# A change to a kernel

A Trainium2 kernel in raw Bass. Each change is traced through the code before it is run; then its result is given, and at the end why.

## The inputs

From the reference program:

~~~python
kernel_name = 'mk_adaln_d1_jaxref_r8_7e6d00'
_drawn_inputs = setup_inputs
def setup_inputs(seed: int=0):
    np.random.seed(seed)
    _w = jnp.asarray
    def _L0_attn_setup():
        import jax, jax.numpy as jnp
        import numpy as np
        B, S, D = (8, 256, 128)
        EPS = 1e-07
        def _loc_weights(steps):
            idx = jnp.arange(steps)
            location = jnp.abs(idx[None, :] - idx[:, None]).astype(jnp.float32)
            lw = 1.0 / (location + EPS) * (location != 0).astype(jnp.float32)
            return lw
        key = jax.random.key(seed)
        kx, kw = jax.random.split(key)
        x = jax.random.normal(kx, (B, S, D), dtype=jnp.float32)
        limit = float(np.sqrt(6.0 / (D + D)))
        W = jax.random.uniform(kw, (D, D), dtype=jnp.float32, minval=-limit, maxval=limit)
        b = jnp.zeros((D,), dtype=jnp.float32)
        return {'x': x, 'W': W, 'b': b}
    _L0_attn_in = _L0_attn_setup()
    def _L0_ffn_setup():
        import jax, jax.numpy as jnp
        import numpy as np
        D_MODEL, D_FF, N_EXPERTS, TOP_K = (128, 512, 8, 2)
        BATCH, SEQ = (2, 256)
        key = jax.random.key(seed)
        ks = jax.random.split(key, 10)
        s = 0.02
        return {'x': jax.random.normal(ks[0], (BATCH, SEQ, D_MODEL), jnp.float32), 'Wg': jax.random.normal(ks[1], (D_MODEL, N_EXPERTS), jnp.float32) * s, 'W1': jax.random.normal(ks[2], (N_EXPERTS, D_MODEL, D_FF), jnp.float32) * s, 'b1': jnp.zeros((N_EXPERTS, D_FF), jnp.float32), 'W2': jax.random.normal(ks[3], (N_EXPERTS, D_FF, D_MODEL), jnp.float32) * s, 'b2': jnp.zeros((N_EXPERTS, D_MODEL), jnp.float32), 'Ws1': jax.random.normal(ks[4], (D_MODEL, D_FF), jnp.float32) * s, 'bs1': jnp.zeros((D_FF,), jnp.float32), 'Ws2': jax.random.normal(ks[5], (D_FF, D_MODEL), jnp.float32) * s, 'bs2': jnp.zeros((D_MODEL,), jnp.float32)}
    _L0_ffn_in = _L0_ffn_setup()
    _L0_c = _w((lambda *s: np.random.randn(*s).astype(np.float32) * 0.05)(8, 128))
    _L0_wmod = _w((lambda *s: np.random.randn(*s).astype(np.float32) * 0.05)(128, 6 * 128) * 128 ** (-0.5))
    _d = {'L0_attn_x': _L0_attn_in['x'], 'L0_attn_W': _L0_attn_in['W'], 'L0_attn_b': _L0_attn_in['b'], 'L0_ffn_Wg': _L0_ffn_in['Wg'], 'L0_ffn_W1': _L0_ffn_in['W1'], 'L0_ffn_b1': _L0_ffn_in['b1'], 'L0_ffn_W2': _L0_ffn_in['W2'], 'L0_ffn_b2': _L0_ffn_in['b2'], 'L0_ffn_Ws1': _L0_ffn_in['Ws1'], 'L0_ffn_bs1': _L0_ffn_in['bs1'], 'L0_ffn_Ws2': _L0_ffn_in['Ws2'], 'L0_ffn_bs2': _L0_ffn_in['bs2'], 'L0_c': _L0_c, 'L0_wmod': _L0_wmod}
    _x0 = _d['L0_attn_x']
    _d['L0_attn_x'] = jax.random.normal(jax.random.fold_in(jax.random.key(seed), 1), (8, 1024, 128), dtype=_x0.dtype)
    del _x0
    return _d
def setup_inputs(seed=0):
    import zlib
    import numpy as np
    out = dict(_drawn_inputs(seed))
    spreads = {'L0_attn_b': (0.0, 0.8),
     'L0_ffn_b1': (0.0, 0.8),
     'L0_ffn_b2': (0.0, 0.462),
     'L0_ffn_bs1': (0.0, 0.8),
     'L0_ffn_bs2': (0.0, 0.336)}
    factors = {'L0_attn_W': 8.0,
     'L0_ffn_Wg': 2.872,
     'L0_ffn_W1': 5.207,
     'L0_ffn_W2': 4.073,
     'L0_ffn_Ws1': 3.706,
     'L0_ffn_Ws2': 2.849}
    for name, (base, spread) in spreads.items():
        noise = np.random.default_rng([zlib.crc32(name.encode()), seed]).standard_normal(out[name].shape)
        drawn = base * np.exp(spread * noise) if base else spread * noise
        out[name] = jnp.asarray(drawn.astype(out[name].dtype))
    for name, factor in factors.items():
        out[name] = (out[name] * factor).astype(out[name].dtype)
    return out
~~~

## The kernel

This version passes the check below. Parts that the changes do not touch are left out, as marked.

~~~python
from contextlib import ExitStack
import numpy as np
import concourse.bass as bass
from concourse import mybir
F32 = mybir.dt.float32
F32R = mybir.dt.float32r
I32 = mybir.dt.int32
U32 = mybir.dt.uint32
ALU = mybir.AluOpType
ACT = mybir.ActivationFunctionType
AX = mybir.AxisListType
P = 128
B, S, D = 8, 1024, 128
G = S // P
# ... lines 15 to 20 left out
ROW = D + 2
# ... lines 22 to 34 left out
AHEAD = 2 + (B - 2) // 2
# ... lines 36 to 38 left out
        self.eng, self.sem, self.start, self.n = eng, sem, start, 0
    def __call__(self, ins, wait=True):
# ... lines 41 to 46 left out
def adaln_moe(nc, x, c_t, wmod, w_att, b_att, wg, packs, out):
    with ExitStack() as ctx:
# ... lines 49 to 52 left out
        def sem(name):
            return ctx.enter_context(nc.semaphore(name))
# ... lines 55 to 58 left out
        before = sb("before", [P, P])
        ones = sb("ones", [P, P])
        lw = sb("lw", [P, (2 * G - 1) * P])
# ... lines 62 to 80 left out
        lw_mask = h2_t[:, 0:(2 * G - 1) * P]
# ... lines 82 to 89 left out
        xhat2 = sb("xhat2", [P, G, D])
        half_sign = xhat2
# ... lines 92 to 101 left out
        row_1 = sb("row_1", [P, G, ROW])
        row_2 = sb("row_2", [P, G, ROW])
        last_1 = work[:, 4 * S:4 * S + G * ROW].rearrange("p (g r) -> p g r", g=G)
        last_2 = work[:, 4 * S + G * ROW:4 * S + 2 * G * ROW].rearrange("p (g r) -> p g r", g=G)
# ... lines 106 to 117 left out
        slot = sb("slot", [P, 2, G], I32)
        last_slot = sb("last_slot", [P, 2, G], I32)
# ... lines 120 to 137 left out
        tile_x = [lw[:, i * K * ROW:(i + 1) * K * ROW].rearrange("p (k r) -> p k r", k=K) for i in range(RING)]
# ... lines 139 to 145 left out
        value = ps("value", [P, 3, 512])
        misc = ps("misc", [P, 512])
        yacc = [value[:, 0, :], value[:, 1, :], misc[:, :]]
        xt_ps = value[:, 2, :]
        def value_at(s):
            return value[:, s // 3, (s % 3) * (D + 1):(s % 3) * (D + 1) + D]
        cond_loaded = sem("cond_loaded")
        small_loaded = sem("small_loaded")
        x_in = [sem(f"x_in{i}") for i in range(3)]
        shared_loaded = sem("shared_loaded")
        const_ready = sem("const_ready")
# ... lines 157 to 162 stand in the diff
        silu_exp = sem("silu_exp")
        silu_ready = sem("silu_ready")
        col_ps_ready = sem("col_ps_ready")
        col_ready = sem("col_ready")
        mod_ps_ready = sem("mod_ps_ready")
        mod_evac = sem("mod_evac")
        mod_step = sem("mod_step")
        ln1_step = sem("ln1_step")
        ln1_moments = sem("ln1_moments")
        ln1_pool_step = sem("ln1_pool_step")
        ln1_rstd = sem("ln1_rstd")
# ... lines 174 to 189 left out
        exp_done = sem("exp_done")
        prob_ready = sem("prob_ready")
        value_step = sem("value_step")
        value_used = sem("value_used")
        att_step = sem("att_step")
        rden_ready = sem("rden_ready")
        ln2_step = sem("ln2_step")
        ln2_moments = sem("ln2_moments")
        ln2_pool_step = sem("ln2_pool_step")
        ln2_rstd = sem("ln2_rstd")
        ln2_xhat = sem("ln2_xhat")
# ... lines 201 to 206 stand in the diff
        logits_ps_ready = sem("logits_ps_ready")
        logits_ready = sem("logits_ready")
        route_step = sem("route_step")
        chosen_ready = sem("chosen_ready")
        gap_ready = sem("gap_ready")
        gap_exp = sem("gap_exp")
        rank_ps_ready = sem("rank_ps_ready")
        rank_used = sem("rank_used")
        carried = sem("carried")
        slots_ready = sem("slots_ready")
        scattered = sem("scattered")
# ... lines 218 to 248 left out
        z_front = [[xhat[:, :, :].rearrange("p g d -> p (g d)"), xhat2[:, :, :].rearrange("p g d -> p (g d)")],
                   [r[:, :, :].rearrange("p g r -> p (g r)")[:, 0:G * D] for r in (row_1, row_2)]]
        block = ctx.enter_context(nc.Block())
        def wait(eng, on, count):
            if not isinstance(count, int) or count > 0:
                eng.wait_ge(on, count)
        def exists(b):
            return not isinstance(b, int) or 0 <= b < B
# ... lines 257 to 264 left out
        def wait_alone(eng, *waits):
            for on, v in waits:
                if not isinstance(v, int) or v > 0:
                    eng.wait_ge(on, v)
                    eng.sem_inc(places_passed, 1)
# ... lines 270 to 316 left out
                    load_results(b + 1, half)
            for half in range(2):
                store(B - 1, half)
            sp.wait_ge(stored, 16 * (SHARED_TILES - FRONT))
        @block.gpsimd
        def _(pool):
            def rstd_1(b0, b1):
                pool.wait_ge(ln1_moments, b1)
                rs = rstd[:, b0 * G:b1 * G]
                nc.gpsimd.tensor_scalar(rs, moments[:, b0 * G:b1 * G, 1], EPS_LN, None, ALU.add).then_inc(ln1_pool_step, b1 - b0)
# ... lines 327 to 332 stand in the diff
            step(nc.gpsimd.memset(before[:, :], 1.0), wait=False)
            step(nc.gpsimd.memset(pad_rows[:, :, :], 0.0))
            step(nc.gpsimd.affine_select(out=ident[:, :], in_=ident[:, :], compare_op=ALU.not_equal, fill=1.0,
                                         base=0, pattern=[[-1, P]], channel_multiplier=1), wait=False)
            step(nc.gpsimd.affine_select(out=offdiag[:, :], in_=offdiag[:, :], compare_op=ALU.not_equal, fill=0.0,
                                         base=0, pattern=[[-1, P]], channel_multiplier=1), wait=False)
            step(nc.gpsimd.affine_select(out=before[:, :], in_=before[:, :], compare_op=ALU.is_gt, fill=0.0,
# ... lines 340 to 347 stand in the diff
            step(nc.gpsimd.memset(earlier[:, 0, :], 0.0), wait=False)
            step(nc.gpsimd.iota(expert_no[:, :, :], pattern=[[0, G], [1, E]], base=0, channel_multiplier=0,
                                allow_small_or_imprecise_dtypes=True), wait=False)
            step(nc.gpsimd.iota(token_no[:, :], pattern=[[1, G]], base=0, channel_multiplier=G,
                                allow_small_or_imprecise_dtypes=True), wait=False)
            step(nc.gpsimd.iota(region_at[:, :], pattern=[[REGION, E]], base=0, channel_multiplier=0,
                                allow_small_or_imprecise_dtypes=True), wait=False)
            step(nc.gpsimd.iota(tile_no[:, :, :], pattern=[[1, ROW_TILES], [0, E]], base=0, channel_multiplier=0,
                                allow_small_or_imprecise_dtypes=True), wait=False)
            step(nc.gpsimd.iota(pad_rows[:, :, D:D + 1].bitcast(I32), pattern=[[0, K]], base=NOWHERE, channel_multiplier=0))
            nc.gpsimd.tensor_copy(carry[0:1, :], region_at[0:1, :]).then_inc(const_ready, 1)
            def modulation(b0, b1, start):
                pool.wait_ge(mod_evac, 2 * b1)
                step = Chain(pool, mod_step, start)
                for at in (0, 2):
                    shift_, scale = (mod[:, b0:b1, at + i, :] for i in range(2))
                    gate = att_gate[:, b0:b1, :] if at == 0 else mod[:, b0:b1, 4, :]
                    sz = half_sign[:, b0:b1, :]
                    step(nc.gpsimd.tensor_scalar(scale, scale, 1.0, None, ALU.add), wait=False)
                    step(nc.gpsimd.tensor_scalar(sz, gate, 0.0, -0.5, ALU.is_ge, ALU.add))
                    step(nc.gpsimd.tensor_tensor(gate, gate, sz, ALU.mult))
                    step(nc.gpsimd.tensor_scalar(gate, gate, 0.125, 4.0, ALU.max, ALU.mult))
                    step(nc.gpsimd.tensor_tensor(gate, gate, sz, ALU.mult))
                    if at == 0:
                        step(nc.gpsimd.tensor_tensor(scale, scale, gate, ALU.mult), wait=False)
                        step(nc.gpsimd.tensor_tensor(shift_, shift_, gate, ALU.mult))
                return start + step.n
            def gate_rows(b, par):
# ... lines 376 to 379 left out
                shift_ = mod[:, bass.ds(b, 1), 0, :].to_broadcast([P, G, D])
                nc.gpsimd.tensor_tensor(h, xhat[:, :, :], scale, ALU.mult).then_inc(gate_step, 1)
                pool.wait_ge(gate_step, b + 1)
                nc.gpsimd.tensor_tensor(h, h, shift_, ALU.add).then_inc(gated, 1)
            def rstd_2(b):
                wait_alone(pool, (ln2_moments, b + 1))
                nc.gpsimd.tensor_scalar(rstd2[:, :], moments2[:, :, 1], EPS_LN, None, ALU.add).then_inc(ln2_pool_step, 1)
                pool.wait_ge(ln2_pool_step, b + 1)
                nc.gpsimd.tensor_tensor(rstd2[:, :], rstd2[:, :], minus_half[:, 0:G], ALU.pow).then_inc(ln2_rstd, 1)
            def expert_rows(b):
                pool.wait_ge(ln2_xhat, b + 1)
                pool.wait_ge(h2t_ps_ready, 2 * b + 2)
                wait(pool, scattered, 16 * 2 * G * b)
                wait(pool, second_rows, b)
                scale = mod[:, bass.ds(b, 1), 3, :].to_broadcast([P, G, D])
                shift_ = mod[:, bass.ds(b, 1), 2, :].to_broadcast([P, G, D])
# ... lines 396 to 406 stand in the diff
            def batch(b, par):
# ... lines 408 to 415 stand in the diff
                    rstd_2(b - 1)
                if isinstance(b, int) and b == 1:
                    rstd_1(AHEAD, B)
                if exists(b - 2):
                    scatter(b - 2)
            rstd_1(1, 2)
            done = modulation(0, 1, 0)
            gate_rows(0, 0)
            done = modulation(1, 2, done)
            batches(pool, batch)
# ... lines 426 to 432 stand in the diff
                    nc.gpsimd.indirect_dma_start(rows_z[:, :], bass.IndirectOffsetOnAxis(ap=tags[par][:, k, 0:1].bitcast(I32), axis=0),
                                                 tile_y[par][:, k, :], None, bounds_check=Z_ROWS - 1, oob_is_err=False).then_inc(y_sent[par], 16)
            with pool.Fori(0, ROW_TILES // RING) as i:
                for par in range(RING):
                    send(RING * i + par, par)
            for par in range(RING):
                pool.wait_ge(y_sent[par], 16 * K * (ROW_TILES // RING))
            pool.wait_ge(y_evac, FRONT)
            def load_front(b, par):
                for k in range(2):
                    nc.gpsimd.dma_start(z_front[par][k], z_v[k, bass.ds(b, 1), :, :].rearrange("b p n -> (b p) n")).then_inc(front_loaded[par], 16)
            def combine_front(b, i, par):
# ... lines 445 to 449 left out
                step(nc.gpsimd.tensor_tensor(z0, z0, z1, ALU.add))
                step(nc.gpsimd.tensor_tensor(z0, z0, gate, ALU.mult))
                step(nc.gpsimd.tensor_tensor(r, r, z0, ALU.add), wait=False)
# ... lines 453 to 458 left out
                for par in range(2):
                    combine_front(2 * i + par, i, par)
                    load_front(2 * i + par + 2, par)
            for par in range(2):
                combine_front(FRONT // 2 - 2 + par, FRONT // 4 - 1, par)
            pool.wait_ge(front_stored, 16 * (FRONT // 2))
        @block.scalar
        def _(act):
            act.dma_start(c_sb[:, :], c_t).then_inc(cond_loaded, 16)
            act.dma_start(wmod_sb[:, :], wmod).then_inc(cond_loaded, 16)
# ... lines 469 to 474 stand in the diff
                for n in range(n0, n1):
                    act.wait_ge(mod_ps_ready, n + 1)
                    if n % 2 == 0:
                        nc.scalar.activation(att_gate[:, n // 2, :], value[:, n % 3, 2 * D:3 * D], ACT.Copy)
                        nc.scalar.activation(mod[:, n // 2, 0:2, :].rearrange("p m d -> p (m d)"),
                                             value[:, n % 3, 0:2 * D], ACT.Copy).then_inc(mod_evac, 1)
                    else:
                        nc.scalar.activation(mod[:, n // 2, 2:5, :].rearrange("p m d -> p (m d)"),
                                             value[:, n % 3, 0:3 * D], ACT.Copy).then_inc(mod_evac, 1)
            def normalise(b):
                act.wait_ge(ln1_ready, b + 1)
                wait(act, ht_ps_ready, 2 * b)
                wait_alone(act, (gated, b))
                for g in range(G):
                    at = b * G + g
                    ins = nc.scalar.activation(xhat[:, g, :], res[:, bass.ds(at, 1), :].rearrange("p o d -> p (o d)"), ACT.Identity,
                                               scale=rstd[:, bass.ds(at, 1)], bias=shift[:, bass.ds(at, 1)])
                ins.then_inc(ln1_xhat, 1)
            def transposed(b, par, half, bank=misc[:, :]):
                wait_alone(act, (ht_ps_ready, 2 * b + half + 1))
                at = slice(half * 512, half * 512 + 512)
                nc.scalar.activation(h_f[half], bank, ACT.Identity,
                                     scale=mod_col[:, 2, bass.ds(b, 1)], bias=mod_col[:, 0, bass.ds(b, 1)]).then_inc(ht_ready, 1)
                act.wait_ge(ht_ready, 2 * b + half + 1)
                nc.scalar.activation(h_hi[par][:, at], h_f[half], ACT.Copy).then_inc(h_hi_ready, 1)
# ... lines 500 to 503 left out
            def weights(b, t):
                act.wait_ge(score_used, G * b + t + 1)
                nc.scalar.activation(prob[:, t % 4, :], prob[:, t % 4, :], ACT.Tanh).then_inc(tanh_done, 1)
                act.wait_ge(tanh_done, G * b + t + 1)
                nc.scalar.activation(prob[:, t % 4, :], prob[:, t % 4, :], ACT.Exp).then_inc(exp_done, 1)
            def second_copy(b):
                act.wait_ge(ln2_h, b + 1)
                nc.scalar.activation(row_2[:, :, 0:D], row_1[:, :, 0:D], ACT.Copy).then_inc(second_rows, 1)
            def stage_h2t(b, half, bank=misc[:, :]):
                wait(act, logits_ps_ready, b)
                wait(act, h2t_kept, b)
                wait_alone(act, (h2t_ps_ready, 2 * b + half + 1))
                nc.scalar.activation(h2_ts[:, half * 512:half * 512 + 512], bank, ACT.Identity,
                                     scale=mod_col[:, 3, bass.ds(b, 1)], bias=mod_col[:, 1, bass.ds(b, 1)]).then_inc(h2t_staged, 1)
            def keep_h2t(b):
                wait_alone(act, (h2t_staged, 2 * b + 2))
                nc.scalar.activation(h2_t[:, bass.ds(b * S, S)], h2_ts[:, :], ACT.Copy).then_inc(h2t_kept, 1)
            def gap_exponent(b):
# ... lines 522 to 545 stand in the diff
                weights(b, 3)
                if exists(b + 1):
                    queries(b + 1, 1 - par, 1)
                weights(b, 4)
                if exists(b - 2):
                    second_copy(b - 2)
                weights(b, 5)
                if exists(b - 1):
                    stage_h2t(b - 1, 0)
                weights(b, 6)
                if exists(b - 1):
                    stage_h2t(b - 1, 1)
                weights(b, 7)
                if exists(b - 1):
                    keep_h2t(b - 1)
                if exists(b + 2):
                    normalise(b + 2)
            normalise(0)
# ... lines 564 to 568 left out
            modulation(0, 2)
            for half in range(2):
                queries(0, 0, half, score[:, 2 + half, :])
            modulation(2, 4)
            batches(act, batch)
            def split_x(n, src):
                act.wait_ge(up_ready, C * n)
                nc.scalar.activation(xt_hi, src, ACT.Copy).then_inc(x_hi_ready, 1)
            def split_w(w):
                nc.scalar.activation(w1_hi, w[:, 0:F], ACT.Copy).then_inc(w_hi_ready, 1)
            def relu(n, w, par):
                for c in range(C):
                    act.wait_ge(up_ready, C * n + c + 1)
                    nc.scalar.activation(hidden[par][:, c, :], score[:, c, :], ACT.Relu,
                                         bias=w[:, B1_AT + c:B1_AT + c + 1]).then_inc(hidden_ready, 1)
            def shared_rows(n):
                return h2_t[:, n * TILE:(n + 1) * TILE]
            act.wait_ge(shared_loaded, 16)
            split_w(w_shared)
            nc.scalar.activation(xt_hi, shared_rows(0), ACT.Copy).then_inc(x_hi_ready, 1)
# ... lines 589 to 596 stand in the diff
            split_x(2, shared_rows(2))
            keep_h2t(B - 1)
            relu(2, w_shared, 0)
            gap_exponent(B - 1)
            for n in range(3, FRONT):
                split_x(n, shared_rows(n))
                relu(n, w_shared, n % 2)
            def prepare(j, i, par):
                act.wait_ge(w_loaded[par], 16 * (i + 1))
                act.wait_ge(up_ready, C * (FRONT + j))
                split_w(w_exp[par])
                act.wait_ge(xt_ps_ready, j + 1)
                split_x(FRONT + j, xt_ps)
# ... lines 610 to 628 left out
            split_x(FRONT + ROW_TILES, shared_rows(FRONT))
# ... lines 630 to 635 left out
        def _(dve):
            def moments_of(b, st, mom, chain, done, rows):
                step = Chain(dve, chain, b)
                wait_alone(dve, rows, (done, b))
# ... lines 640 to 645 left out
                ins.then_inc(done, 1)
# ... lines 647 to 649 left out
            def shift_1(b0, b1):
                dve.wait_ge(ln1_rstd, b1)
                nc.vector.scalar_tensor_tensor(out=shift[:, b0 * G:b1 * G], in0=moments[:, b0 * G:b1 * G, 0], scalar=-1.0,
                                               in1=rstd[:, b0 * G:b1 * G], op0=ALU.mult, op1=ALU.mult).then_inc(ln1_ready, b1 - b0)
            def moments_2(b):
                moments_of(b, stats2, moments2, ln2_step, ln2_moments, (value_used, b + 1))
            moments_1(0)
            step = Chain(dve, silu_step, 0)
            dve.wait_ge(silu_exp, 1)
            step(nc.vector.tensor_scalar(silu[:, :], silu[:, :], 1.0, None, ALU.add))
            step(nc.vector.reciprocal(silu[:, :], silu[:, :]))
            step(nc.vector.tensor_tensor(silu[:, :], silu[:, :], c_sb[:, :], ALU.mult))
            nc.vector.tensor_copy(silu_b[:, :, :], silu[:, :].rearrange("p (b o) -> p b o", o=1).to_broadcast([P, B, P])).then_inc(silu_ready, 1)
            dve.wait_ge(col_ps_ready, 1)
            nc.vector.tensor_copy(mod_col[:, 0:2, :].rearrange("p m b -> p (m b)"), misc[:, 0:2 * B])
            nc.vector.tensor_scalar(mod_col[:, 2:4, :].rearrange("p m b -> p (m b)"), misc[:, 2 * B:4 * B], 1.0, None, ALU.add).then_inc(col_ready, 1)
# ... lines 666 to 673 stand in the diff
                lw_chain(nc.vector.reciprocal(lw[:, at], lw[:, at]))
                lw_chain(nc.vector.scalar_tensor_tensor(out=lw[:, at], in0=lw_mask[:, at], scalar=0.0, in1=lw[:, at], op0=ALU.not_equal, op1=ALU.mult))
            def split_h(b, par, half):
                at = slice(half * 512, half * 512 + 512)
                dve.wait_ge(h_hi_ready, 2 * b + half + 1)
                nc.vector.tensor_tensor(h_lo[par][:, at], h_f[half], h_hi[par][:, at].bitcast(F32), ALU.subtract).then_inc(h_split, 1)
            def split_q(b, par, half, bank=misc[:, :]):
                at = slice(half * 512, half * 512 + 512)
                dve.wait_ge(q_hi_ready, 2 * b + half + 1)
                nc.vector.scalar_tensor_tensor(out=q_lo[par][:, at], in0=bank, scalar=batt_sb[:, 0:1], in1=q_hi[par][:, at].bitcast(F32),
                                               op0=ALU.add, op1=ALU.subtract).then_inc(qt_ready, 1)
            half_w = lw[:, (G - 1) * P:(G - 1) * P + S // 2], lw[:, (G - 1) * P + S // 2:(G - 1) * P + S]
            lw_chain(nc.vector.reciprocal(half_w[0], half_w[0]))
# ... lines 687 to 690 left out
            lw_chain(nc.vector.reciprocal(half_w[1], half_w[1]))
# ... lines 692 to 694 left out
            lw_chain(nc.vector.scalar_tensor_tensor(out=lw[:, at], in0=lw_mask[:, at], scalar=0.0, in1=lw[:, at], op0=ALU.not_equal, op1=ALU.mult))
            dve.wait_ge(const_ready, 1)
            nc.vector.memset(den[:, :], 0.0)
            shift_1(1, 2)
            def normalise_2(b):
                dve.wait_ge(ln2_rstd, b + 1)
                wait(dve, ln2_h, b)
                for g in range(G):
                    ins = nc.vector.tensor_scalar(xhat2[:, g, :], res[:, bass.ds(b * G + g, 1), :].rearrange("p o d -> p (o d)"),
                                                  moments2[:, g, 0:1], rstd2[:, g:g + 1], ALU.subtract, ALU.mult)
                ins.then_inc(ln2_xhat, 1)
            def weigh(b, t):
                if isinstance(b, int) and b == 0 and t > 0:
# ... lines 708 to 711 left out
                nc.vector.tensor_tensor(prob[:, t % 4, :].rearrange("p (h n) -> p h n", h=2), score[:, 2 * (t % 2):2 * (t % 2) + 2, :],
                                        lw[:, at:at + S].rearrange("p (h n) -> p h n", h=2), ALU.mult).then_inc(score_used, 1)
            def clear_diagonal(b, t):
                dve.wait_ge(exp_done, G * b + t + 1)
                own = prob[:, t % 4, t * P:(t + 1) * P]
                nc.vector.tensor_tensor(own, own, offdiag[:, :], ALU.mult).then_inc(prob_ready, 1)
            def attend(b):
                dve.wait_ge(value_step, G * b + G)
                step = Chain(dve, att_step, b)
                for i in range(3):
                    n = min(3, G - 3 * i)
                    col = value[:, i, 0:n * (D + 1)].rearrange("p (s d) -> p s d", d=D + 1)[:, :, D]
                    ins = nc.vector.tensor_scalar(den[:, 3 * i:3 * i + n], col, EPS_ATT, None, ALU.add)
# ... lines 725 to 727 left out
                for s in range(G):
                    r = res[:, bass.ds(b * G + s, 1), :].rearrange("p o d -> p (o d)")
                    ins = nc.vector.scalar_tensor_tensor(out=r, in0=value_at(s), scalar=rden[:, s:s + 1], in1=r, op0=ALU.mult, op1=ALU.add)
                ins.then_inc(value_used, 1)
            def choose(b):
# ... lines 733 to 748 left out
                step(nc.vector.tensor_tensor(chosen[:, :, :], hot_1[:, :, :], hot_2[:, :, :], ALU.add))
                wait(dve, rank_ps_ready, b)
                for g in range(G):
                    ins = nc.vector.tensor_tensor(earlier[:, g + 1, :], earlier[:, g, :], chosen[:, g, :], ALU.add)
# ... lines 753 to 756 left out
            def take_ranks(b):
                dve.wait_ge(rank_ps_ready, b + 1)
                rank = misc[:, 0:E].rearrange("p (o e) -> p o e", o=1).to_broadcast([P, G, E])
                nc.vector.tensor_tensor(place[:, :, :], earlier[:, 0:G, :], rank, ALU.add).then_inc(rank_used, 1)
                nc.vector.tensor_tensor(carry[:, :], carry[:, :], earlier[:, G, :], ALU.add).then_inc(carried, 1)
            def assign(b, both_rows=(row_1, row_2), slot=slot):
                first_rows, other_rows = both_rows
# ... lines 764 to 766 left out
                step(nc.vector.tensor_tensor(hot_1[:, :, :], hot_1[:, :, :], place[:, :, :], ALU.mult), wait=False)
                step(nc.vector.tensor_tensor(hot_2[:, :, :], hot_2[:, :, :], place[:, :, :], ALU.mult))
                step(nc.vector.tensor_reduce(slot_f[:, 0, :], hot_1[:, :, :], AX.X, ALU.add), wait=False)
                step(nc.vector.tensor_reduce(slot_f[:, 1, :], hot_2[:, :, :], AX.X, ALU.add))
                dve.wait_ge(gap_exp, b + 1)
                step(nc.vector.tensor_scalar(gap_1[:, :], gap_e[:, :], 1.0, None, ALU.add))
                step(nc.vector.reciprocal(w_first[:, :], gap_1[:, :]))
                step(nc.vector.tensor_tensor(w_second[:, :], w_first[:, :], gap_e[:, :], ALU.mult))
                dve.wait_ge(ln2_h, b + 1)
                step(nc.vector.tensor_copy(slot[:, :, :], slot_f[:, :, :]), wait=False)
# ... lines 777 to 779 left out
                step(nc.vector.tensor_scalar(other_rows[:, :, D].bitcast(I32), token_no[:, :], float(T), None, ALU.add))
                nc.vector.tensor_scalar(token_no[:, :], token_no[:, :], float(S), None, ALU.add).then_inc(slots_ready, 1)
                dve.wait_ge(slots_ready, b + 1)
                assert CHOOSE + step.n == ROUTE, step.n
            def split_x(n, src):
                dve.wait_ge(x_hi_ready, n + 1)
                nc.vector.tensor_tensor(xt_lo, src, xt_hi.bitcast(F32), ALU.subtract).then_inc(x_split, 1)
# ... lines 787 to 789 left out
            def batch(b, par):
                weigh(b, 0)
                if isinstance(b, int) and b == 0:
                    moments_1(2)
                if isinstance(b, int) and b == 1:
                    moments_1(AHEAD)
                weigh(b, 1)
                if exists(b - 2):
                    take_ranks(b - 2)
                if exists(b - 1):
# ... lines 800 to 802 left out
                if exists(b + 1):
# ... lines 804 to 806 left out
                if exists(b + 1):
                    split_h(b + 1, 1 - par, 1)
                    split_q(b + 1, 1 - par, 0)
                if exists(b - 1):
                    moments_2(b - 1)
                if isinstance(b, int) and b == 0:
                    moments_1(3)
                if isinstance(b, int) and b == 1:
                    moments_1(AHEAD + 1)
                clear_diagonal(b, 2)
                weigh(b, 4)
                if exists(b + 1):
                    split_q(b + 1, 1 - par, 1)
                clear_diagonal(b, 3)
                if exists(b - 1):
                    normalise_2(b - 1)
                if isinstance(b, int) and b == 0:
                    moments_1(4)
                if isinstance(b, int) and b == 1:
                    moments_1(AHEAD + 2)
                weigh(b, 5)
# ... lines 828 to 839 stand in the diff
                    clear_diagonal(b, G - 1)
                    split_w(w_shared, 0)
                    split_x(0, shared_rows(0))
                if exists(b - 1):
                    choose(b - 1)
                if exists(b + 1):
                    clear_diagonal(b, G - 1)
            def shared_rows(n):
                return h2_t[:, n * TILE:(n + 1) * TILE]
            def last_rows():
                dve.wait_ge(ln2_xhat, B)
                dve.wait_ge(h2t_ps_ready, 2 * B)
                dve.wait_ge(score_ready, G * B)
                step = Chain(dve, last_step, 0)
                scale = mod[:, B - 1:B, 3, :].to_broadcast([P, G, D])
# ... lines 855 to 865 stand in the diff
                par, half = n % 2, n % 2
                dve.wait_ge(down_ready, n + 1)
                step = Chain(dve, y_step, 2 * n)
                bias = w_shared[:, B2_AT:PACK].rearrange("p (o d) -> p o d", o=1).to_broadcast([P, K, D])
                step(nc.vector.tensor_tensor(tile_y[par][:, :, :], yacc[par].rearrange("p (k d) -> p k d", k=K), bias, ALU.add))
                gate = mod[:, n // 2:n // 2 + 1, 4, :].to_broadcast([P, K, D])
# ... lines 872 to 878 stand in the diff
            choose(B - 1)
            shared(1)
            split_x(3, shared_rows(3))
            take_ranks(B - 1)
            assign(B - 1, (last_1, last_2), last_slot)
            shared(2)
            split_x(4, shared_rows(4))
            shared(3)
            dve.wait_ge(total_ps_ready, 1)
            step = Chain(dve, table_step, 0)
            step(nc.vector.tensor_tensor(count[:, :], misc[:, 0:E], region_at[:, :], ALU.subtract))
            step(nc.vector.tensor_scalar(count_i[:, :], count[:, :], float(TILE - 1), None, ALU.add))
# ... lines 891 to 893 left out
            for e in range(1, E):
                step(nc.vector.tensor_tensor(ends[:, e:e + 1], ends[:, e - 1:e], tiles_f[:, e:e + 1], ALU.add))
            split_x(5, shared_rows(5))
# ... lines 897 to 899 left out
            step(nc.vector.tensor_reduce(tile_e[:, :], past[:, :, :], AX.X, ALU.add))
            step(nc.vector.tensor_tensor(past[:, :, :], past[:, :, :], tiles_b, ALU.mult))
            step(nc.vector.tensor_reduce(tile_s[:, :], past[:, :, :], AX.X, ALU.add))
            step(nc.vector.tensor_tensor(tile_s[:, :], tile_no[:, :, 0], tile_s[:, :], ALU.subtract))
            step(nc.vector.tensor_scalar(tile_u[:, :], tile_e[:, :], float(E), -float(TILE), ALU.is_lt, ALU.mult))
            step(nc.vector.tensor_tensor(tile_s[:, :], tile_s[:, :], tile_u[:, :], ALU.mult))
            step(nc.vector.scalar_tensor_tensor(out=tile_r[:, :], in0=tile_e[:, :], scalar=float(REGION), in1=tile_s[:, :],
                                                op0=ALU.mult, op1=ALU.subtract))
            step(nc.vector.tensor_copy(table_r[:, :], tile_r[:, :]), wait=False)
            step(nc.vector.tensor_scalar(table_e[:, :], tile_e[:, :], float(E - 1), None, ALU.min))
            nc.vector.tensor_tensor(pad_at[:, :], count[:, :], region_at[:, :], ALU.add).then_inc(table_ready, 1)
            for n in range(4, FRONT):
                if 5 < n + 1 < FRONT:
                    split_x(n + 1, shared_rows(n + 1))
                shared(n)
            def prepare(j, par):
                split_w(w_exp[par], 1 + j)
                split_x(FRONT + j, xt_ps)
            def expert(i, par, first=False, last=False):
# ... lines 919 to 921 left out
                else:
                    split_w(w_shared, 1 + ROW_TILES)
                    split_x(FRONT + ROW_TILES, shared_rows(FRONT))
# ... lines 925 to 929 left out
                nc.vector.tensor_tensor(tile_y[par][:, :, :], yacc[par].rearrange("p (k d) -> p k d", k=K), bias, ALU.add).then_inc(y_evac, 1)
                dve.wait_ge(tagged, j + 1)
                dve.wait_ge(y_evac, FRONT + j + 1)
                for k in range(K):
                    ins = nc.vector.tensor_scalar(tile_y[par][:, k, :], tile_y[par][:, k, :], tags[par][:, k, 1:2], None, ALU.mult)
# ... lines 935 to 945 left out
            def evacuate(b, half, last=False):
# ... lines 947 to 954 left out
                nc.vector.tensor_tensor(tile_y[half][:, :, :], yacc[half].rearrange("p (k d) -> p k d", k=K), bias, ALU.add).then_inc(y_evac, 1)
            def finish(b, half):
# ... lines 957 to 960 left out
                for k in range(2):
                    step(nc.vector.tensor_tensor(y, y, z_half[half][k].rearrange("p (k d) -> p k d", k=K), ALU.add))
                gate = mod[:, bass.ds(b, 1), 4, :].to_broadcast([P, K, D])
                step(nc.vector.tensor_tensor(y, y, gate, ALU.mult))
                r = res[:, bass.ds(b * G + K * half, K), :]
                nc.vector.tensor_tensor(r, r, y, ALU.add).then_inc(fin_ready, 1)
# ... lines 967 to 978 left out
        def _(pe):
# ... lines 980 to 984 left out
            def modulation(n0, n1):
                for n in range(n0, n1):
                    if n >= 3:
                        pe.wait_ge(mod_evac, n - 2)
                    half = (n % 2) * (MOD // 2)
                    nc.tensor.matmul(value[:, n % 3, 0:MOD // 2], silu_b[:, n // 2, :], wmod_sb[:, half:half + MOD // 2],
                                     start=True, stop=True).then_inc(mod_ps_ready, 1)
# ... lines 992 to 996 left out
            def transpose_h(b, half, bank=misc):
                pe.wait_ge(ln1_xhat, b + 1)
                if half and bank is misc:
                    pe.wait_ge(ht_ready, 2 * b + 1)
                if exists(b - 3):
                    pe.wait_ge(rank_used if half else logits_ready, b - 2)
                misc_rows(xhat, half, bank).then_inc(ht_ps_ready, 1)
# ... lines 1004 to 1008 left out
            def queries(b, par, half, bank=misc):
                pe.wait_ge(h_split, 2 * b + 1 + half)
                if bank is misc:
# ... lines 1012 to 1033 left out
            def transpose_h2(b, half, bank=misc):
                pe.wait_ge(ln2_xhat, b + 1)
                if half and bank is misc:
                    pe.wait_ge(h2t_staged, 2 * b + 1)
                misc_rows(xhat2, half, bank).then_inc(h2t_ps_ready, 1)
            def gate_logits(b):
                pe.wait_ge(h2t_staged, 2 * b + 2)
                for g in range(G):
                    ins = nc.tensor.matmul(misc[:, g * E:(g + 1) * E], h2_ts[:, g * P:(g + 1) * P], wg_sb[:, :], start=True, stop=True)
                ins.then_inc(logits_ps_ready, 1)
            def ranks(b):
                pe.wait_ge(chosen_ready, b + 1)
                nc.tensor.matmul(misc[:, 0:E], before[:, :], earlier[:, G, :], start=True, stop=False)
                nc.tensor.matmul(misc[:, 0:E], ones[:, :], carry[:, :], start=False, stop=True).then_inc(rank_ps_ready, 1)
            def batch(b, par):
# ... lines 1049 to 1058 stand in the diff
                if exists(b - 2):
                    if exists(b + 1):
                        pe.wait_ge(ht_ready, 2 * b + 3)
                    ranks(b - 2)
# ... lines 1063 to 1072 stand in the diff
                if exists(b + 1):
                    queries(b + 1, 1 - par, 0)
                scores(b, par, 4)
                values(b, par, 1)
                if exists(b + 1):
                    queries(b + 1, 1 - par, 1)
                scores(b, par, 5)
                values(b, par, 2)
                scores(b, par, 6)
                values(b, par, 3)
                if exists(b - 1):
                    if exists(b + 1):
# ... lines 1085 to 1090 left out
                if exists(b - 1):
                    transpose_h2(b - 1, 1)
                values(b, par, 5)
                if exists(b - 1):
# ... lines 1095 to 1097 left out
            modulation(0, 4)
# ... lines 1099 to 1198 left out
~~~

## The check

Each version is built for the chip and then run in the instruction-level simulator with its race detector on. The run must end, and the outputs must be finite and agree with the reference within bounds. A version can fail by a data race, a semaphore race, a deadlock, NaN or inf, wrong values, a read of memory that it has not written, or a refusal by the build. The simulator fills memory that was never written with NaN and refuses most reads of bytes that still belong to an earlier tile.

## Change 1, to the kernel above

~~~diff
--- before.py
+++ after.py
@@ -157,6 +157,7 @@
         const_step = sem("const_step")
         places_passed = sem("places_passed")
         distance_ready = sem("distance_ready")
+        distance_abs = sem("distance_abs")
         silu_step = sem("silu_step")
         lw_step = sem("lw_step")
         last_step = sem("last_step")
@@ -201,6 +202,7 @@
         ln2_mod_step = sem("ln2_mod_step")
         ln2_h = sem("ln2_h")
         second_rows = sem("second_rows")
+        last_second = sem("last_second")
         h2t_ps_ready = sem("h2t_ps_ready")
         h2t_staged = sem("h2t_staged")
         h2t_kept = sem("h2t_kept")
@@ -327,6 +329,8 @@
                 pool.wait_ge(ln1_pool_step, b1)
                 nc.gpsimd.tensor_tensor(rs, rs, minus_half[:, 0:(b1 - b0) * G], ALU.pow).then_inc(ln1_rstd, b1 - b0)
             step = Chain(pool, const_step, 0)
+            nc.gpsimd.iota(lw_mask[:, :].rearrange("p (g q) -> p g q", q=P), pattern=[[1, 2 * G - 1], [G, P]],
+                           base=-(G - 1), channel_multiplier=-G, allow_small_or_imprecise_dtypes=True).then_inc(distance_ready, 1)
             step(nc.gpsimd.memset(minus_half[:, :], -0.5), wait=False)
             step(nc.gpsimd.memset(ident[:, :], 0.0), wait=False)
             step(nc.gpsimd.memset(offdiag[:, :], 1.0), wait=False)
@@ -340,8 +344,6 @@
                                          base=0, pattern=[[1, P]], channel_multiplier=-1), wait=False)
             step(nc.gpsimd.memset(ones[:, :], 1.0), wait=False)
             step(nc.gpsimd.memset(h_ones[:, :, :, D:D + 1], 1.0), wait=False)
-            nc.gpsimd.iota(lw_mask[:, :].rearrange("p (g q) -> p g q", q=P), pattern=[[1, 2 * G - 1], [G, P]],
-                           base=-(G - 1), channel_multiplier=-G, allow_small_or_imprecise_dtypes=True).then_inc(distance_ready, 1)
             pool.wait_ge(const_step, step.now())
             rstd_1(0, 1)
             step(nc.gpsimd.memset(carry[:, :], 0.0), wait=False)
@@ -396,11 +398,11 @@
                 nc.gpsimd.tensor_tensor(xhat2[:, :, :], xhat2[:, :, :], scale, ALU.mult).then_inc(ln2_mod_step, 1)
                 pool.wait_ge(ln2_mod_step, b + 1)
                 nc.gpsimd.tensor_tensor(row_1[:, :, 0:D], xhat2[:, :, :], shift_, ALU.add).then_inc(ln2_h, 1)
-            def scatter(b, both_rows=(row_1, row_2), slot=slot):
+            def scatter(b, both_rows=(row_1, row_2), slot=slot, second=second_rows):
                 wait_alone(pool, (slots_ready, b + 1))
                 for k, rows in enumerate(both_rows):
                     if k == 1:
-                        wait_alone(pool, (second_rows, b + 1))
+                        wait_alone(pool, (second, 1 if second is last_second else b + 1))
                     for g in range(G):
                         nc.gpsimd.indirect_dma_start(rows_x[:, :], bass.IndirectOffsetOnAxis(ap=slot[:, k, g:g + 1], axis=0),
                                                      rows[:, g, :], None).then_inc(scattered, 16)
@@ -408,8 +410,8 @@
                 if exists(b + 1):
                     gate_rows(b + 1, 1 - par)
                 if isinstance(b, int) and b == 0:
+                    modulation(2, B, done)
                     rstd_1(2, AHEAD)
-                    modulation(2, B, done)
                 if exists(b - 2):
                     expert_rows(b - 2)
                 if exists(b - 1):
@@ -426,7 +428,7 @@
             expert_rows(B - 2)
             rstd_2(B - 1)
             scatter(B - 2)
-            scatter(B - 1, (last_1, last_2), last_slot)
+            scatter(B - 1, (last_1, last_2), last_slot, last_second)
             def send(j, par):
                 wait_alone(pool, (y_ready, j + 1))
                 for k in range(K):
@@ -469,6 +471,8 @@
             act.dma_start(watt_sb[:, :], w_att).then_inc(small_loaded, 16)
             act.dma_start(batt_sb[:, :], b_att).then_inc(small_loaded, 16)
             act.dma_start(wg_sb[:, :], wg).then_inc(small_loaded, 16)
+            act.wait_ge(distance_ready, 1)
+            nc.scalar.activation(lw[:, :], lw_mask[:, :], ACT.Abs).then_inc(distance_abs, 1)
             act.wait_ge(cond_loaded, 32)
             nc.scalar.activation(silu[:, :], c_sb[:, :], ACT.Exp, scale=-1.0).then_inc(silu_exp, 1)
             def modulation(n0, n1):
@@ -522,24 +526,21 @@
                 act.wait_ge(gap_ready, b + 1)
                 nc.scalar.activation(gap_e[:, :], gap[:, :], ACT.Exp).then_inc(gap_exp, 1)
             def batch(b, par):
+                if exists(b + 1) and not (isinstance(b, int) and b == 0):
+                    transposed(b + 1, 1 - par, 0)
+                weights(b, 0)
                 if isinstance(b, int) and b == 0:
-                    weights(b, 0)
-                    normalise(1)
-                    transposed(1, 1, 0)
                     modulation(4, 7)
-                elif exists(b + 1):
-                    transposed(b + 1, 1 - par, 0)
-                if not (isinstance(b, int) and b == 0):
-                    weights(b, 0)
                 if exists(b - 2):
                     gap_exponent(b - 2)
                 weights(b, 1)
                 if isinstance(b, int) and b == 0:
                     modulation(7, 10)
+                    normalise(1)
+                    transposed(1, 1, 0)
+                    modulation(10, 2 * B)
                 if exists(b + 1):
                     transposed(b + 1, 1 - par, 1)
-                if isinstance(b, int) and b == 0:
-                    modulation(10, 2 * B)
                 weights(b, 2)
                 if exists(b + 1):
                     queries(b + 1, 1 - par, 0)
@@ -589,8 +590,8 @@
             gap_exponent(B - 2)
             act.wait_ge(value_step, G * B)
             relu(0, w_shared, 0)
+            split_x(1, shared_rows(1))
             second_copy(B - 2)
-            split_x(1, shared_rows(1))
             relu(1, w_shared, 1)
             stage_h2t(B - 1, 0)
             stage_h2t(B - 1, 1, xt_ps)
@@ -666,8 +667,7 @@
             shift_1(0, 1)
             moments_1(1)
             lw_chain = Chain(dve, lw_step, 0)
-            dve.wait_ge(distance_ready, 1)
-            lw_chain(nc.vector.scalar_tensor_tensor(out=lw[:, :], in0=lw_mask[:, :], scalar=-1.0, in1=lw_mask[:, :], op0=ALU.mult, op1=ALU.max))
+            dve.wait_ge(distance_abs, 1)
             lw_chain(nc.vector.tensor_scalar(lw[:, :], lw[:, :], EPS_ATT, None, ALU.add))
             def location_weights(t):
                 at = slice((G - 1 - t) * P, (G - t) * P)
@@ -828,12 +828,12 @@
                 clear_diagonal(b, 4)
                 if exists(b - 2):
                     assign(b - 2)
-                if isinstance(b, int) and b == 0:
-                    shift_1(2, AHEAD)
                 weigh(b, 6)
                 clear_diagonal(b, 5)
                 weigh(b, 7)
                 clear_diagonal(b, 6)
+                if isinstance(b, int) and b == 0:
+                    shift_1(2, AHEAD)
                 if isinstance(b, int) and b == 1:
                     shift_1(AHEAD, B)
                 if not exists(b + 1):
@@ -855,11 +855,12 @@
                 shift_ = mod[:, B - 1:B, 2, :].to_broadcast([P, G, D])
                 step(nc.vector.tensor_tensor(xhat2[:, :, :], xhat2[:, :, :], scale, ALU.mult))
                 nc.vector.tensor_tensor(last_1[:, :, 0:D], xhat2[:, :, :], shift_, ALU.add).then_inc(ln2_h, 1)
-                nc.vector.tensor_tensor(last_2[:, :, 0:D], xhat2[:, :, :], shift_, ALU.add).then_inc(second_rows, 1)
+                nc.vector.tensor_tensor(last_2[:, :, 0:D], xhat2[:, :, :], shift_, ALU.add).then_inc(last_second, 1)
             batches(dve, batch)
             attend(B - 1)
             take_ranks(B - 2)
             moments_2(B - 1)
+            split_x(1, shared_rows(1))
             assign(B - 2)
             normalise_2(B - 1)
             def shared(n):
@@ -872,7 +873,6 @@
                 step(nc.vector.tensor_tensor(tile_y[par][:, :, :], tile_y[par][:, :, :], gate, ALU.mult))
                 r = res[:, (n // 2) * G + K * half:(n // 2) * G + K * half + K, :]
                 nc.vector.tensor_tensor(r, r, tile_y[par][:, :, :], ALU.add).then_inc(y_evac, 1)
-            split_x(1, shared_rows(1))
             shared(0)
             last_rows()
             split_x(2, shared_rows(2))
@@ -1049,10 +1049,10 @@
                 scores(b, par, 0)
                 if exists(b - 1):
                     values(b - 1, 1 - par, G - 2)
-                if exists(b + 1):
-                    transpose_h(b + 1, 0)
                 if isinstance(b, int) and b == 0:
                     modulation(4, 7)
+                elif exists(b + 1):
+                    transpose_h(b + 1, 0)
                 scores(b, par, 1)
                 if exists(b - 1):
                     values(b - 1, 1 - par, G - 1)
@@ -1063,10 +1063,12 @@
                 if isinstance(b, int) and b == 0:
                     modulation(7, 10)
                 scores(b, par, 2)
+                if isinstance(b, int) and b == 0:
+                    transpose_h(1, 0)
+                    modulation(10, 2 * B)
                 if exists(b + 1):
                     transpose_h(b + 1, 1)
                 if isinstance(b, int) and b == 0:
-                    modulation(10, 2 * B)
                     pe.wait_ge(mod_evac, 2 * B)
                 scores(b, par, 3)
                 values(b, par, 0)
~~~

### Trace

1. Hunks in order.
 - New semaphores `distance_abs` and `last_second`.
 - Pool: the `iota` into `lw_mask` (columns 0 to 1919 of `h2_t`) moves ahead of the memsets.
 - Pool `scatter`: gains `second`, so the last scatter waits on `last_second` at 1.
 - Pool batch 0: `modulation(2, B, done)` now comes before `rstd_1(2, AHEAD)`.
 - ACT: a new Abs from `lw_mask` to `lw`.
 - ACT batch 0: `normalise(1)`, `transposed(1, 1, 0)` and the three modulation pieces are reordered.
 - ACT tail: `split_x(1)` goes before `second_copy(B - 2)`.
 - DVE: the negate/max step on `lw` is removed, with a wait on `distance_abs` in its place.
 - DVE: `shift_1(2, AHEAD)` moves after `clear_diagonal(b, 6)`.
 - DVE: `last_rows` increments `last_second`, and `split_x(1)` moves before `assign(B - 2)`.
 - PE batch 0: `transpose_h(1, 0)` moves after `scores(b, par, 2)`, and `modulation(10, 2 * B)` moves ahead of `transpose_h(1, 1)`.

2. Distance operands. The iota gives (g - 7) + 8q - 8p over 15 groups of 128, which is 1920 columns, the width of `lw`. These are small integers, exact in fp32. The old line computed max(-x, x), and Abs gives the same. Abs reads and writes SBUF from ACT, which is legal. The Trainium skill's page "ScalarE: Activation LUTs" puts abs among the filler functions of every set, with a budget of 1 ULP.

3. Distance ordering. The iota increments `distance_ready`, and ACT waits for 1 before it reads. ACT's instruction itself increments `distance_abs`, and DVE waits for 1 before `lw_chain(nc.vector.tensor_scalar(lw[:, :], ...))`. DVE later reads `lw_mask` directly as a not-equal-to-zero mask. Pool's write reaches it through both semaphores, and the signs are untouched by Abs since it writes `lw`. Does Pool wait on anything before the iota? No line stands between it and the start of its stream except definitions, so ACT cannot be held for ever. The silu path on DVE waits `silu_exp`, which ACT now issues after Abs, and Abs needs nothing from DVE. There is no cycle.

4. Does the lost DVE step upset a count? `lw_chain` counts its own steps, and every printed use is through the chain object. Lines 687 to 690, 692 to 694 and 708 to 711 are left out; no absolute count on `lw_step` is printed. Are the earlier writes of `lw` and `lw_mask` safe against other users of those bytes? The printed aliases are `tile_x`, used in the expert phase, and `h2_t`, first kept by `keep_h2t(0)` in batch 1. ACT reaches that after `weights(1, 7)`, whose wait on `score_used` follows every location weight on DVE. The left-out allocations cannot be checked.

5. PE and ACT in batch 0.
 - PE: scores 0, modulation 4 to 6, scores 1, modulation 7 to 9, scores 2, `transpose_h(1, 0)`, modulation 10 to 15, `transpose_h(1, 1)`, wait `mod_evac` 16, scores 3.
 - ACT: weights 0, modulation 4 to 6, weights 1, modulation 7 to 9, `normalise(1)`, `transposed(1, 1, 0)`, modulation 10 to 15, `transposed(1, 1, 1)`, weights 2.
 
 PE n=4 waits `mod_evac` 2 and n=6 waits 4; ACT's `modulation(2, 4)` before the batch supplies 4. PE n=7 waits 5 and n=9 waits 7, met by ACT's `modulation(4, 7)`. PE n=10 waits 8 and n=12 waits 10, met by ACT's `modulation(7, 10)`. PE n=13 waits 11, which ACT gives inside its last piece as PE supplies n=10. The two sequences agree.

6. Could the transposes lock them? `transpose_h(1, 0)` waits `ln1_xhat` 2. `normalise(1)` on ACT comes before its wait for PE's transpose, and needs `ln1_ready` 2 (`shift_1(1, 2)` ran before the batches), `ht_ps_ready` 2 and `gated` 1. `transposed(1, 1, 0)` waits `ht_ps_ready` 3, given before PE's modulation 10. `transpose_h(1, 1)` waits `ht_ready` 3, given by that `transposed`. Scores 2 reuses the score banks of t=0, which DVE's `weigh(0, 0)` frees; DVE's `weigh(b, 1)` also precedes its first split of batch 1. Neither half of the transpose needs scores 3. No cycle closes.

7. PSUM in batch 0. Modulation writes `value[:, n % 3]` only after the evacuation of n-3, by `pe.wait_ge(mod_evac, n - 2)`. `values(0, 0)` stays behind `pe.wait_ge(mod_evac, 2 * B)`. The transpose uses `misc`, a different bank, and now runs later than it did. The bank-sharing warning of the Trainium skill's page "PSUM — Partial Sum Buffer" is therefore met.

8. Pool batch 0. `gate_rows(1)` needs `ln1_xhat` 2. `modulation(2, B, done)` waits `mod_evac` 16, which ACT reaches before weights 2. Then `rstd_1(2, 5)` waits `ln1_moments` 5; DVE produces moments 2, 3 and 4 without needing `ln1_rstd`. `ln1_pool_step` goes 2 to 5 and the wait is 5. `half_sign` is `xhat2`; DVE's first `normalise_2(0)` waits `ln2_rstd` 1, which Pool issues after this modulation. Each modulation ends on a waiting step, so later Pool readers of `mod` see landed data even across Q7 cores.

9. `shift_1(2, AHEAD)` later. ACT's `normalise(2)` waits `ln1_ready` 3, after `weights(0, 7)`. DVE passes `weigh(0, 7)` and `clear_diagonal(0, 6)` without `normalise(2)`, then `shift_1` raises the count from 2 to 5. For batch 1, `shift_1(AHEAD, B)` raises it to 8. For b above 0 the ACT and PE bodies keep their old sequence, and b=7 skips the transposes on both.

10. Second rows. ACT increments `second_rows` for batches 0 to 6, total 7. Pool's `scatter(6)` waits 7 and `expert_rows(6)` waits 6. With ACT's copy of batch 6 later, could DVE's last increment have stood in for it? It now goes to `last_second`, whose only increment is in `last_rows` and whose only printed wait is 1. The conditional picks 1 by identity with `last_second`.

11. `ln2_h` in the tail. DVE raises it to 8 in `last_rows`, and ACT's `second_copy(6)` waits 7 and is no longer before DVE's `split_x(1)`. DVE passed `dve.wait_ge(ln2_h, b + 1)` at 7 in `assign(6)` before its increment, so Pool's seventh must already be in. The added increment cannot release ACT early.

12. `split_x(1)` in the tail. ACT writes `xt_hi` after `up_ready` at C, so PE has finished reading tile 0, and DVE's `xt_lo` write follows through `x_hi_ready` 2. DVE now holds `assign(6)` and `normalise_2(7)` behind this. ACT reaches it after `gap_exponent(6)`, fed by `choose(6)` in batch 7, and after `relu(0)`, which needs PE's first up pass. DVE's tile 0 splits were issued inside batch 7. PE's tail is left out; ACT's `relu(0)`, `relu(1)`, then `stage_h2t(B - 1, 0)` fits an up pass that precedes the last transpose. `second_copy(6)` needs Pool's `expert_rows(6)`, which needs `normalise_2(6)` of batch 7, not `assign(6)`. No printed cycle.

13. Weighing. No fault is found in the printed lines. The riskiest new access is ACT's Abs write of `lw` followed by DVE's in-place add, closed by `dve.wait_ge(distance_abs, 1)`. The riskiest new order is DVE's early `split_x(1)`, closed for data by ACT's `act.wait_ge(up_ready, C * n)`, with the PE tail unseen. The forecast is a pass.

Verdict before the run: it passes the check (chance of passing: 87 in 100).

### Result

The version passed the check.

## Why change 1 passed

A near version failed with a semaphore race:

~~~text
SemaphoreRace: DVE (I-3825) increments semaphore 154:second_rows from 7 to 8 and is not ordered after Pool (I-997)'s wait for it >= 7, which can be met by Activation (I-2041) (incremented it to 7) and also by this update: on hardware the wait may pass after either.
~~~

From that version to this one:

~~~diff
--- before.py
+++ after.py
@@ -203,4 +203,5 @@
         ln2_h = sem("ln2_h")
         second_rows = sem("second_rows")
+        last_second = sem("last_second")
         h2t_ps_ready = sem("h2t_ps_ready")
         h2t_staged = sem("h2t_staged")
@@ -398,9 +399,9 @@
                 pool.wait_ge(ln2_mod_step, b + 1)
                 nc.gpsimd.tensor_tensor(row_1[:, :, 0:D], xhat2[:, :, :], shift_, ALU.add).then_inc(ln2_h, 1)
-            def scatter(b, both_rows=(row_1, row_2), slot=slot):
+            def scatter(b, both_rows=(row_1, row_2), slot=slot, second=second_rows):
                 wait_alone(pool, (slots_ready, b + 1))
                 for k, rows in enumerate(both_rows):
                     if k == 1:
-                        wait_alone(pool, (second_rows, b + 1))
+                        wait_alone(pool, (second, 1 if second is last_second else b + 1))
                     for g in range(G):
                         nc.gpsimd.indirect_dma_start(rows_x[:, :], bass.IndirectOffsetOnAxis(ap=slot[:, k, g:g + 1], axis=0),
@@ -428,5 +429,5 @@
             rstd_2(B - 1)
             scatter(B - 2)
-            scatter(B - 1, (last_1, last_2), last_slot)
+            scatter(B - 1, (last_1, last_2), last_slot, last_second)
             def send(j, par):
                 wait_alone(pool, (y_ready, j + 1))
@@ -855,5 +856,5 @@
                 step(nc.vector.tensor_tensor(xhat2[:, :, :], xhat2[:, :, :], scale, ALU.mult))
                 nc.vector.tensor_tensor(last_1[:, :, 0:D], xhat2[:, :, :], shift_, ALU.add).then_inc(ln2_h, 1)
-                nc.vector.tensor_tensor(last_2[:, :, 0:D], xhat2[:, :, :], shift_, ALU.add).then_inc(second_rows, 1)
+                nc.vector.tensor_tensor(last_2[:, :, 0:D], xhat2[:, :, :], shift_, ALU.add).then_inc(last_second, 1)
             batches(dve, batch)
             attend(B - 1)
~~~

The place most easily broken is the end of `second_rows`. ACT's `second_copy` raises it once for each of batches 0 to 6, to 7, and Pool's `scatter(B - 2)` waits for 7 before it sends `row_2`.

In the near version DVE's `last_rows` raised the same semaphore from 7 to 8. The message says that Pool's wait for >= 7 could be met by Activation's update or by DVE's. In the printed code the seventh Activation increment is `second_copy(B - 2)`, and DVE's only increment is on the `last_2` write. If DVE's increment came before ACT's, a count of 7 would not tell which writer had finished. The rule behind the message: an increment that a >= wait does not count, but that could meet it in place of a counted one, must be ordered after the wait, or after the increments that the wait counts.

The passing kernel shared the semaphore too. There ACT issued `second_copy(B - 2)` before `split_x(1, shared_rows(1))`, and DVE's own `split_x(1)` waited on `x_hi_ready` before `last_rows`, so ACT's seventh increment came first. This change puts the copy after the split, so that path is gone.

`then_inc(last_second, 1)` removes DVE from `second_rows`. `1 if second is last_second else b + 1` gives the last scatter its own count, with one increment and one wait. No run on a chip is shown.

The trace in hindsight. The forecast was right. Step 10 decided it: seven ACT increments on `second_rows`, DVE's moved to `last_second`, one wait at 1. It asked whether DVE's increment could stand in for ACT's, which is the near version's race. It did not name the `x_hi_ready` path that had protected the sharing before. Steps 4 and 12 rested partly on left-out lines (allocations, PE's tail); the pass settles both for the simulator, including the early `split_x(1)` and the Abs write of `lw`.

To carry over. When two engines increment one semaphore and a change moves an instruction that carries one of those increments past a handoff to the other engine, check that the first engine's last increment is still ordered before the other's, or that the wait is, or that each has its own semaphore.
